# Gated cross-attention with layer norm and a ternary-weight GELU feed-forward block

A Trainium2 kernel in raw Bass, and a series of changes to it. Each change is traced through the code, then its result is given.

The kernel handles batches in groups of two: each group is normalised, projected to queries, keys and values, scored over sixteen heads in four units of four heads per batch, and projected back into `xres`; a second loop then runs the ternary feed-forward block. Queries and keys are kept as high and low 16-bit parts in `qk16`, and the sync engine's DMAs lay them out in `qk_rows`, where rows 0 to 63 feed `scores` and rows 64 to 127 feed the rough scores from which the softmax shift is taken. Buffers such as `qk16` and `qk_rows` exist once per group parity, so a group reuses what the group two before it used. Each engine runs its own instruction stream, and counted semaphores alone order the streams: `qk_moved` and `max_moved` count DMA completions in steps of 16, while `scored`, `rough_scored`, `maxT_copied` and the other semaphores of the compute engines step by 1.

## The inputs

The reference program's inputs, by name, type and shape:

~~~text
x: float32 [128, 128, 256]
ctx_768: float32 [128, 128, 192]
mask_BxS2_bf1: bool [128, 128]
g_xattn: float32 [1]
g_ffn: float32 [1]
L0_xattn_Wq: float32 [256, 256]
L0_xattn_Wk: float32 [192, 256]
L0_xattn_Wv: float32 [192, 256]
L0_xattn_Wo: float32 [256, 256]
L0_ffn_W1: float32 [1024, 256]
L0_ffn_b1: float32 [1024]
L0_ffn_W2: float32 [256, 1024]
L0_ffn_b2: float32 [256]
~~~

## The kernel

This version passes the check below. Parts that the changes do not touch are left out, as marked.

~~~python
from contextlib import ExitStack
import concourse.bass as bass
from concourse import mybir
F32 = mybir.dt.float32
F16 = mybir.dt.float16
BF16 = mybir.dt.bfloat16
I32 = mybir.dt.int32
U8 = mybir.dt.uint8
ACT = mybir.ActivationFunctionType
ALU = mybir.AluOpType
AX = mybir.AxisListType
HEADS = 16
EPS = 1e-5
NEWTON = 3
RSQRT_SEED = float(0x5F3759DF)
LN_PARTS = 5 + 3 * NEWTON
SEED_PARTS = 4
ROOT_PARTS = 2 + 4 * NEWTON
class Group:
    def __init__(self, half, parity):
        self.half, self.parity = half, parity
    def after(self, k):
        s = self.parity + k
        return Group(self.half + s // 2, s % 2)
    @property
    def n(self):
        return self.half * 2 + self.parity
    def batch(self, b):
        return self.half * 4 + (2 * self.parity + b)
def bass_gated_cross_attention_ternary_ffn(
    nc: bass.Bass, x, ctx_in, mask, g_xattn, g_ffn, wq, wk, wv, wo, w1, b1, w2, b2, out
):
    B, S, D = x.shape
    C = ctx_in.shape[2]
    FF = w1.shape[0]
    P = 128
    HD = D // HEADS
    KD = D // P
    CK = C // 2
    WS = 64.0
    T = 2 * S
    NG = B // 2
    UH = 4
    UNITS = HEADS // UH
    VW = 2 * (HD + 1)
    VH = HD + 1
    VC = 32
    SK = 64
    FB = FF // P
    QB = 4
    NQ = B // QB
    SCALE = float(HD) ** -0.5
    HR = 3 * HD
    SR = HR + 2
    RB = 64
    RK = 64
    MOVES = 5
    MAX_UNIT = 64.0
    LAG = 2
    HBUF = 4
    assert S == P and D == KD * P and CK <= P and C == 2 * CK and UH * S == 512 and B % 8 == 0 and FB % HBUF == 0
    x_v = x.rearrange("b s d -> s b d")
    out_v = out.rearrange("b s d -> s b d")
    ctx_v = ctx_in.rearrange("b s c -> s b c")
    with ExitStack() as top:
        def sem(name):
            return top.enter_context(nc.semaphore(name))
        def sb(name, shape, dt, where=top):
            return where.enter_context(nc.sbuf_tensor(name, shape, dt))
        xres = sb("xres", [P, B, D], F32)
        ident = sb("ident", [P, P], F32)
        ident16 = sb("ident16", [P, P], F16)
# ... lines 73 to 82 left out
        one = ExitStack()
        qk_rows = [None] * 2
        for p in range(2):
            qk_rows[p] = sb(f"qk_rows{p}", [P, 2, HEADS // KD, 2, KD, S], F16, one)
        wq16 = sb("wq16", [P, 2, KD, D], F16, one)
        wk16 = sb("wk16", [CK, 2, 2, D], F16, one)
# ... lines 89 to 98 left out
        QL, KH, QH, KL = range(4)
        qk16 = [sb(f"qk16_{p}", [P, 2, 4, KD, S], F16, one) for p in range(2)]
        v16_all = [sb(f"v16_{p}", [P, 2 * HEADS * VW + VC], F16, one) for p in range(2)]
        v16 = [v[:, 0:2 * HEADS * VW].rearrange("p (b h c) -> p b h c", b=2, h=HEADS) for v in v16_all]
        prob = [sb(f"prob{p}", [P, UH * S], F32, one) for p in range(UNITS)]
        wq_raw = prob[0][:].rearrange("p (k n) -> p k n", k=KD)
        wk_raw = prob[1][0:CK].rearrange("p (k n) -> p k n", k=2)
# ... lines 106 to 111 left out
        rsum = sb("rsum", [P, 2, HEADS], F32, one)
        attn = [sb(f"attn{p}", [P, HEADS, HD], F32, one) for p in range(2)]
        attnT16 = sb("attnT16", [P, 2, KD, T], F16, one)
        maskT = attn[0][:].rearrange("p h d -> p (h d)")[:, 0:P]
# ... lines 116 to 133 left out
        bank = [top.enter_context(nc.psum_tensor(f"bank{i}", [P, 512], F32)) for i in range(8)]
# ... lines 135 to 146 left out
        mask_counted = sem("mask_counted")
        mask_set = sem("mask_set")
        masks_picked, v_masked = sem("masks_picked"), sem("v_masked")
        gates_in = sem("gates_in")
        gates_set, gate_scaled = sem("gates_set"), sem("gate_scaled")
        x_in = sem("x_in")
        ctx_loaded = [sem(f"ctx_loaded{p}") for p in range(2)]
        ln_step = sem("ln_step")
        ln_ready, ln_done = sem("ln_ready"), sem("ln_done")
        seed_step, root_seeded, root_step = sem("seed_step"), sem("root_seeded"), sem("root_step")
        x_split, x_transposed, xT_copied = sem("x_split"), sem("x_transposed"), sem("xT_copied")
        ctx_split, ctx_transposed, ctxT_copied = sem("ctx_split"), sem("ctx_transposed"), sem("ctxT_copied")
        q_made, q_high, q_split = sem("q_made"), sem("q_high"), sem("q_split")
        k_made, k_high, k_split = sem("k_made"), sem("k_high"), sem("k_split")
        v_made, v_high, v_split = sem("v_made"), sem("v_high"), sem("v_split")
        qk_moved = [sem(f"qk_moved{b}") for b in range(2)]
        weights_high, weights_split = sem("weights_high"), sem("weights_split")
        rough_scored, max_taken = sem("rough_scored"), sem("max_taken")
        max_rounded, max_split = sem("max_rounded"), sem("max_split")
        max_transposed, maxT_copied = sem("max_transposed"), sem("maxT_copied")
        max_moved = [sem(f"max_moved{b}") for b in range(2)]
        scored, exp_done, prob_split = sem("scored"), sem("exp_done"), sem("prob_split")
        weighed, sums_taken, norm_done = sem("weighed"), sem("sums_taken"), sem("norm_done")
        attn_transposed, attnT_high, attnT_split = sem("attn_transposed"), sem("attnT_high"), sem("attnT_split")
        projected, x1_done = sem("projected"), sem("x1_done")
        ffn_in, b1_in, ffn_b2_in = sem("ffn_in"), sem("b1_in"), sem("ffn_b2_in")
        w_step, w_summed, w_ternary = sem("w_step"), sem("w_summed"), sem("w_ternary")
        w_transposed, wT_copied = sem("w_transposed"), sem("wT_copied")
        b2_scaled = sem("b2_scaled")
        y_step, y_ready, y_done = sem("y_step"), sem("y_ready"), sem("y_done")
        y_transposed, y_high, y_split = sem("y_transposed"), sem("y_high"), sem("y_split")
        biased = sem("biased")
        h_made, gelu_done, h_split = sem("h_made"), sem("gelu_done"), sem("h_split")
        h_used, y_added = sem("h_used"), sem("y_added")
        y_out = [sem(f"y_out{p}") for p in range(2)]
        NC_SETS = 3
        pj_halves = pj_bank[:].rearrange("p (b n) -> p b n", b=2)
        def halves_of(g, i):
            return qk16[g.parity][:, :, i].rearrange("p b m s -> p b (m s)")
        def rows_of(g, b, rows, i):
            return qk_rows[g.parity][rows, b, :, i].rearrange("d j m s -> d j (m s)")
        def move_q(sp, g, b, split, free):
            if free is not None:
                sp.wait_ge(scored, free)
            sp.wait_ge(q_split, split)
            sp.dma_start(rows_of(g, b, slice(0, HD), 0), qk16[g.parity][:, b, QH].rearrange("p m s -> p (m s)")
                         ).then_inc(qk_moved[b], 16)
        def move_k(sp, g, b, split):
            sp.wait_ge(k_split, split)
            sp.dma_start(rows_of(g, b, slice(0, HD), 1), qk16[g.parity][:, b, KH].rearrange("p m s -> p (m s)")
                         ).then_inc(qk_moved[b], 16)
            for r, i in ((HD, QL), (2 * HD, QH), (RB, KH)):
                sp.dma_start(qk_rows[g.parity][r:r + HD, b].rearrange("d j i m s -> d j (i m s)"),
                             qk16[g.parity][:, b, i:i + 2].rearrange("p i m s -> p (i m s)")).then_inc(qk_moved[b], 16)
        def move_max(sp, g, b, copied):
            sp.wait_ge(maxT_copied, copied)
            sp.dma_start(qk_rows[g.parity][HR:SR, b].rearrange("d j i m s -> d (j i m s)"), smaxT[b][:]).then_inc(max_moved[b], 16)
        def load_x(sp, half):
            sp.dma_start(xres[:, bass.ds(half * QB, QB), :], x_v[:, bass.ds(half * QB, QB), :]).then_inc(x_in, 16)
        def load_ctx(sp, g):
            sp.dma_start(ctx_sb[g.parity][:], ctx_v[:, bass.ds(g.batch(0), 2), :]).then_inc(
                ctx_loaded[g.parity], 16)
        def sp_group(sp, g, left):
            first = isinstance(g.half, int) and g.n == 0
            def held(value):
                return value if isinstance(value, int) else sp.snap(value)
            split1, split2 = held(g.n + 2), held(g.n + 3)
            scored_before = None if first else held(2 * UNITS * g.n)
            scored_b0 = held((g.n + 3) * (2 * UNITS) - 5 * UNITS)
            max_b1, max_b0 = held(g.batch(1) + 1), held(g.batch(0) + 3)
            x_past = held(g.half + 3) if g.parity == 0 else None
            if left >= 3:
                sp.wait_ge(ctx_transposed, split1)
                load_ctx(sp, g.after(3))
            if first:
                sp.wait_ge(rough_scored, UNITS + 1)
            if left >= 1:
                move_q(sp, g.after(1), 1, split1, scored_before)
                move_k(sp, g.after(1), 1, split1)
            move_max(sp, g, 1, max_b1)
            if left >= 2:
                move_q(sp, g.after(2), 0, split2, scored_b0)
            if g.parity == 0 and left >= 6:
                sp.wait_ge(ln_ready, x_past)
                load_x(sp, g.half + 3)
            if left >= 1:
                move_max(sp, g.after(1), 0, max_b0)
            if left >= 2:
                move_k(sp, g.after(2), 0, split2)
        def halves(x, part):
            return x.bitcast(F16)[:, (1, 0)[part]::2]
        def transpose_x(pe, g, tr_free):
            for busy in tr_free:
                pe.wait_ge(*busy)
            pe.wait_ge(x_split, g.n + 1)
            for part in range(2):
                for k in range(KD):
                    for b in range(2):
                        o = ((part * KD + k) * 2 + b) * S
                        last = pe.transpose(pv_bank[1][:].bitcast(F16)[:, o:o + S],
                                            halves(xln[:, b, k * P:(k + 1) * P], part), ident16[:])
            last.then_inc(x_transposed, 1)
            return [(xT_copied, g.n + 1)]
        def transpose_ctx(pe, g, tr_free):
# ... lines 251 to 261 left out
        SPLIT = ((0, 0), (0, 1), (1, 0))
        def by_batch(m):
            return pj_bank[:].rearrange("p (b m s) -> p m b s", m=KD, b=2)[:, m]
        def typed(x, part):
            return x.bitcast((BF16, F16)[part])
# ... lines 267 to 287 left out
                last.then_inc(k_made, 1)
        def project_v(pe, g, b):
            for k in range(2):
                for i, (wp, xp) in enumerate(SPLIT):
                    last = pe.matmul(pv_bank[0][:, b * D:(b + 1) * D],
                                     typed(ctxT16[g.parity][:, xp, k, b * S:(b + 1) * S], xp),
                                     wv16[:, wp, k, :], start=(k == 0 and i == 0 and b == 0),
                                     stop=(k == 1 and i == 2), skip_group_check=True)
            if b == 1:
                last.then_inc(v_made, 1)
        def rough_free(pe, g, b, u):
            n = g.batch(b) * UNITS + u
            if not (isinstance(n, int) and n < 2):
                pe.wait_ge(max_taken, n - 1)
            if u == 0:
                pe.wait_ge(qk_moved[b], 16 * MOVES * (g.n + 1))
        def rough_head(pe, g, b, u, c):
            q, k = (qk_rows[g.parity][RB:RB + RK, b, (u * UH + c) // KD, i, c % KD, :] for i in (1, 0))
            return pe.matmul(sm_bank[u % 2][:, c * S:(c + 1) * S], q, k, start=True, stop=True)
        def rough_scores(pe, g, b, u):
            rough_free(pe, g, b, u)
            for c in range(UH):
                last = rough_head(pe, g, b, u, c)
            last.then_inc(rough_scored, 1)
        max_bank = (pv_bank[1], tr_bank)
        def transpose_max(pe, g, b, tr_free):
            for busy in tr_free:
                pe.wait_ge(*busy)
            n = g.batch(b)
            pe.wait_ge(max_split, n + 1)
            pe.transpose(max_bank[b][:, 0:S // 2].bitcast(F16), smax16_all[:, b, :],
                         ident16[:]).then_inc(max_transposed, 1)
            return [(maxT_copied, n + 1)]
        def scores(pe, g, b, u, rough=None):
            n = g.batch(b) * UNITS + u
            if rough is not None:
                rough_free(pe, *rough)
            if u == 0:
                pe.wait_ge(max_moved[b], 16 * (g.n + 1))
            if not (isinstance(n, int) and n < 2):
                pe.wait_ge(exp_done, n - 1)
            for c in range(UH):
                if rough is not None:
                    made = rough_head(pe, *rough, c)
                    if c == UH - 1:
                        made.then_inc(rough_scored, 1)
                q, k = (qk_rows[g.parity][0:SK, b, (u * UH + c) // KD, i, c % KD, :] for i in (0, 1))
                last = pe.matmul(st_bank[u % 2][:, c * S:(c + 1) * S], k, q, start=True, stop=True)
            last.then_inc(scored, 1)
        def weigh(pe, g, b, u):
            n = g.batch(b)
            pe.wait_ge(prob_split, n * UNITS + (u + 1))
            if b == 0 and u == 0:
                pe.wait_ge(v_masked, g.n + 1)
# ... lines 342 to 344 left out
            for c in range(UH):
# ... lines 346 to 348 left out
                v_high = v16_all[g.parity][:, first + VH:first + VH + VC]
                high = prob[u][:].bitcast(BF16)[:, 2 * c * S + 1:2 * (c + 1) * S:2]
                low = prob[u][:].bitcast(F16)[:, 2 * c * S:2 * (c + 1) * S:2]
                pe.matmul(o, high, v_high, start=True, stop=False)
                pe.matmul(o, high, v_low, start=False, stop=False)
                last = pe.matmul(o, low, v_high, start=False, stop=True)
            last.then_inc(weighed, 1)
# ... lines 356 to 377 left out
        def pe_first(pe):
# ... lines 379 to 382 left out
            pe.matmul(st_bank[1][:, 0:B], ones[:], vmask, start=True, stop=True).then_inc(mask_counted, 1)
            g0, g1, g2 = Group(0, 0), Group(0, 1), Group(1, 0)
            pe.wait_ge(ln_done, 2)
            pv = transpose_x(pe, g0, [])
# ... lines 387 to 404 left out
            project_k(pe, g1, 0)
            for u in range(2, UNITS):
                rough_scores(pe, g0, 0, u)
            project_k(pe, g1, 1)
# ... lines 409 to 411 left out
        def pe_group(pe, g, left):
            first = isinstance(g.half, int) and g.n == 0
            second = isinstance(g.half, int) and g.n == 1
            before, g1, g2, g3 = g.after(-1), g.after(1), g.after(2), g.after(3)
            if first:
                tr, pv = [(ctxT_copied, 2)], [(maxT_copied, 1)]
# ... lines 418 to 422 left out
            if left >= 2:
                pe.wait_ge(k_split, g.n + 2)
                tr = transpose_ctx(pe, g2, tr)
                project_q(pe, g2, 0)
            scores(pe, g, 0, 1, (g1, 0, 0) if left >= 1 else None)
            if not first:
                weigh(pe, before, 1, 3)
            if left >= 2:
                project_q(pe, g2, 1)
            tr = transpose_max(pe, g, 1, tr)
            scores(pe, g, 0, 2, (g1, 0, 1) if left >= 1 else None)
            weigh(pe, g, 0, 0)
            if left >= 3:
                pv = transpose_x(pe, g3, pv)
            scores(pe, g, 0, 3, (g1, 0, 2) if left >= 1 else None)
            weigh(pe, g, 0, 1)
            if not first:
                tr = transpose_attn(pe, before, tr)
            if left >= 2:
                pe.wait_ge(q_split, g.n + 3)
                project_k(pe, g2, 0)
            scores(pe, g, 1, 0, (g1, 0, 3) if left >= 1 else None)
            weigh(pe, g, 0, 2)
            if left >= 2:
                project_k(pe, g2, 1)
            scores(pe, g, 1, 1, (g1, 1, 0) if left >= 1 else None)
            weigh(pe, g, 0, 3)
            if left >= 1:
                pv = transpose_max(pe, g1, 0, pv)
            scores(pe, g, 1, 2, (g1, 1, 1) if left >= 1 else None)
            if not first:
                tr = project_out(pe, before, tr)
            for busy in pv:
                pe.wait_ge(*busy)
            weigh(pe, g, 1, 0)
            scores(pe, g, 1, 3, (g1, 1, 2) if left >= 1 else None)
            weigh(pe, g, 1, 1)
            if left >= 1:
# ... lines 461 to 463 left out
            if left == 0:
                for u in range(2, UNITS):
                    weigh(pe, g, 1, u)
                tr = transpose_attn(pe, g, tr)
                project_out(pe, g, tr)
        def permuted(w, m):
            return w[:, m * P:(m + 1) * P].rearrange("p (d j) -> p d j", d=HD)
        def permuted_raw(raw, m):
            return raw.rearrange("p (j m d) -> p m d j", m=KD, d=HD)[:, m]
        def apply_x(act, g):
            act.wait_ge(ln_ready, g.half + 1)
            if not (isinstance(g.half, int) and g.n == 0):
                act.wait_ge(x_transposed, g.n)
            for b in range(2):
                r = 2 * g.parity + b
                act.activation(xln[:, b, :], row_of(g.batch(b)), ACT.Identity, bias=norm[:, 1, r:r + 1],
                               scale=norm[:, 0, r:r + 1]).then_inc(ln_done, 1)
        def copy_xT(act, g):
            act.wait_ge(x_transposed, g.n + 1)
            if not (isinstance(g.half, int) and g.n == 0):
                act.wait_ge(q_made, g.n)
            act.copy(xT16[:].rearrange("p i k t -> p (i k t)"), pv_bank[1][:].bitcast(F16)).then_inc(xT_copied, 1)
        def copy_ctxT(act, g):
            act.wait_ge(ctx_transposed, g.n + 1)
            if not (isinstance(g.half, int) and g.n < 2):
                act.wait_ge(v_made, g.n - 1)
            act.copy(ctxT16[g.parity][:].rearrange("p i k t -> p (i k t)"),
                     tr_bank[0:CK].bitcast(F16)).then_inc(ctxT_copied, 1)
        def high_q(act, g):
            act.wait_ge(q_made, g.n + 1)
            if not (isinstance(g.half, int) and g.n < 2):
                for b in range(2):
                    act.wait_ge(qk_moved[b], 16 * MOVES * (g.n - 1))
            act.activation(halves_of(g, QH), pj_halves, ACT.Identity, bias=0.0,
                           scale=1.0 / WS).then_inc(q_high, 1)
        def high_k(act, g):
            act.wait_ge(k_made, g.n + 1)
            act.activation(halves_of(g, KH), pj_halves, ACT.Identity, bias=0.0,
                           scale=1.0 / WS).then_inc(k_high, 1)
        def high_v(act, g):
            act.wait_ge(v_made, g.n + 1)
            if not (isinstance(g.half, int) and g.n < 2):
                act.wait_ge(weighed, 2 * UNITS * (g.n - 1))
            act.wait_ge(masks_picked, g.n + 1)
            for b in range(2):
                last = act.activation(v16[g.parity][:, b, :, VH:VH + HD],
                                      pv_bank[0][:, b * D:(b + 1) * D].rearrange("p (h d) -> p h d", h=HEADS),
                                      ACT.Identity, bias=0.0, scale=masks[g.parity][:, b:b + 1])
            last.then_inc(v_high, 1)
        def copy_maxT(act, g, b):
            n = g.batch(b)
            act.wait_ge(max_transposed, n + 1)
            if not (isinstance(g.half, int) and g.n == 0):
                act.wait_ge(max_moved[b], 16 * g.n)
            act.copy(smaxT[b][:],
                     max_bank[b][0:4 * HEADS, 0:S // 2].bitcast(F16)).then_inc(maxT_copied, 1)
        def exponentials(act, g, b, u):
            n = g.batch(b) * UNITS + u
            act.wait_ge(scored, n + 1)
            if not (isinstance(n, int) and n < UNITS):
                act.wait_ge(weighed, n - (UNITS - 1))
            act.activation(prob[u][:], st_bank[u % 2][:], ACT.Exp, bias=0.0,
                           scale=masks[g.parity][:, 2 + b:3 + b]).then_inc(exp_done, 1)
        def copy_attnT(act, g):
            act.wait_ge(attn_transposed, g.n + 1)
            if not (isinstance(g.half, int) and g.n == 0):
                act.wait_ge(projected, g.n)
            act.copy(attnT16[:, 0].rearrange("p k t -> p (k t)"), tr_bank[:]).then_inc(attnT_high, 1)
# ... lines 532 to 542 left out
        def act_first(act):
            g0, g1 = Group(0, 0), Group(0, 1)
            apply_x(act, g0)
            act.wait_ge(gates_in, 32)
# ... lines 547 to 556 left out
            copy_ctxT(act, g1)
            apply_x(act, g0.after(2))
            high_q(act, g1)
            copy_xT(act, g0.after(2))
            copy_maxT(act, g0, 0)
            high_k(act, g1)
            apply_x(act, g0.after(3))
        def act_group(act, g, left):
            first = isinstance(g.half, int) and g.n == 0
            g1, g2, g3 = g.after(1), g.after(2), g.after(3)
            before, g4 = g.after(-1), g.after(4)
            exponentials(act, g, 0, 0)
            if not first:
# ... lines 570 to 594 left out
        def ln_part(dve, i, rows, step, base, ready):
# ... lines 596 to 605 left out
            elif i == 2:
                dve.tensor_scalar(half, meanvar[:, :, 1], EPS, -0.5, ALU.add, ALU.mult)
                last = dve.tensor_scalar(t, meanvar[:, :, 1], EPS, None, ALU.add)
            elif i == 3:
                last = dve.tensor_scalar(y.bitcast(I32), t.bitcast(I32), -0.5, RSQRT_SEED, ALU.mult, ALU.add)
# ... lines 611 to 622 left out
        def row_of(batch):
            return xres[:, bass.ds(batch, 1), :].rearrange("p o d -> p (o d)")
        def norm_x(dve, half, parts):
            for i in parts:
                if i == 0:
                    dve.wait_ge(x_in, 16 * (half + 1))
                if i == LN_PARTS - 2 and not (isinstance(half, int) and half == 0):
                    dve.wait_ge(ln_done, QB * half)
                rows = [row_of(half * QB + b) for b in range(QB)] if i == 0 else ()
                ln_part(dve, i, rows, ln_step, half * (LN_PARTS - 1), ln_ready)
        def seed_x(dve, half, i):
# ... lines 634 to 645 left out
            elif i == 2:
                dve.wait_ge(seed_step, past * (SEED_PARTS - 1) + 2)
                dve.tensor_scalar(newton[:, 2, :], meanvar[:, :, 1], EPS, -0.5, ALU.add, ALU.mult)
                last = dve.tensor_scalar(newton[:, 0, :], meanvar[:, :, 1], EPS, None, ALU.add)
            else:
                dve.wait_ge(seed_step, past * (SEED_PARTS - 1) + 3)
# ... lines 652 to 679 left out
        def low_x(pool, g):
            pool.wait_ge(ln_done, 2 * (g.n + 1))
            x = xln[:].rearrange("p b d -> p (b d)")
            pool.tensor_tensor(x.bitcast(F16)[:, 0::2], x, x.bitcast(BF16)[:, 1::2], ALU.subtract).then_inc(x_split, 1)
        def low_ctx(pool, g):
            pool.wait_ge(ctx_loaded[g.parity], 16 * (g.half + 1))
            x = ctx_sb[g.parity][:].rearrange("p b c -> p (b c)")
            pool.tensor_tensor(x.bitcast(F16)[:, 0::2], x, x.bitcast(BF16)[:, 1::2], ALU.subtract).then_inc(ctx_split, 1)
        def low_attn(dve, g):
            dve.wait_ge(attnT_high, g.n + 1)
            dve.tensor_tensor(attnT16[:, 1].rearrange("p k t -> p (k t)"), tr_bank[:],
                              attnT16[:, 0].rearrange("p k t -> p (k t)"), ALU.subtract).then_inc(attnT_split, 1)
        def low_q(dve, g):
            dve.wait_ge(q_high, g.n + 1)
            dve.scalar_tensor_tensor(halves_of(g, QL), pj_halves, 1.0 / WS,
                                     halves_of(g, QH), ALU.mult,
                                     ALU.subtract).then_inc(q_split, 1)
        def low_k(dve, g):
            dve.wait_ge(k_high, g.n + 1)
            dve.scalar_tensor_tensor(halves_of(g, KL), pj_halves, 1.0 / WS,
                                     halves_of(g, KH), ALU.mult,
                                     ALU.subtract).then_inc(k_split, 1)
# ... lines 702 to 713 left out
        def pick_masks(pool, g):
            if not (isinstance(g.half, int) and g.n < 2):
                pool.wait_ge(weighed, 2 * UNITS * (g.n - 1))
            pool.tensor_tensor(masks[g.parity][:].rearrange("p (i b) -> p i b", i=2),
                               ve[:, :, bass.ds(g.batch(0), 2)],
# ... lines 719 to 723 left out
        def low_v(dve, g):
            dve.wait_ge(v_high, g.n + 1)
            for b in range(2):
                last = dve.scalar_tensor_tensor(
                    v16[g.parity][:, b, :, 0:HD],
                    pv_bank[0][:, b * D:(b + 1) * D].rearrange("p (h d) -> p h d", h=HEADS),
                    masks[g.parity][:, b:b + 1], v16[g.parity][:, b, :, VH:VH + HD], ALU.mult, ALU.subtract)
            last.then_inc(v_split, 1)
        def take_max(dve, g, b, u):
            n = g.batch(b) * UNITS + u
            dve.wait_ge(rough_scored, n + 1)
            dve.tensor_reduce(smax[:, b, u * UH:(u + 1) * UH],
                              sm_bank[u % 2][:].rearrange("p (h j) -> p h j", h=UH), AX.X,
                              ALU.max).then_inc(max_taken, 1)
        def round_max(dve, g, b):
            n = g.batch(b)
            dve.wait_ge(max_taken, (n + 1) * UNITS)
            dve.tensor_scalar(smax16[:, b, 0, :, 0], smax[:, b, :].rearrange("p (j m) -> p j m", m=KD), 1.0 / MAX_UNIT, None,
                              ALU.mult).then_inc(max_rounded, 1)
        def low_max(dve, g, b):
            n = g.batch(b)
            dve.wait_ge(max_rounded, n + 1)
            dve.scalar_tensor_tensor(smax16[:, b, 1, :, 0], smax[:, b, :].rearrange("p (j m) -> p j m", m=KD),
                                     1.0 / MAX_UNIT, smax16[:, b, 0, :, 0], ALU.mult, ALU.subtract).then_inc(max_split, 1)
        def sum_weighed(dve, g, b):
            n = g.batch(b)
            dve.wait_ge(weighed, (n + 1) * UNITS)
            pv = pv_bank[b][:].rearrange("p (h c) -> p h c", h=HEADS)
            dve.reciprocal(rsum[:, b, :], pv[:, :, HD]).then_inc(sums_taken, 1)
        def normalise(dve, g, b):
            dve.wait_ge(sums_taken, g.batch(b) + 1)
            if not (isinstance(g.half, int) and g.n == 0):
                dve.wait_ge(attn_transposed, g.n)
            pv = pv_bank[b][:].rearrange("p (h c) -> p h c", h=HEADS)
            dve.tensor_tensor(attn[b][:], pv[:, :, 0:HD], rsum[:, b, :].unsqueeze(2).to_broadcast([P, HEADS, HD]),
                              ALU.mult).then_inc(norm_done, 1)
        def add_attention(dve, g):
            dve.wait_ge(projected, g.n + 1)
            if isinstance(g.half, int) and g.n == 0:
                dve.wait_ge(gate_scaled, 1)
            rows = xres[:, bass.ds(g.batch(0), 2), :]
            dve.scalar_tensor_tensor(rows, tr_bank[:].rearrange("p (b d) -> p b d", b=2), gate_xw, rows, ALU.mult,
                                     ALU.add).then_inc(x1_done, 1)
        def dve_first(dve):
# ... lines 768 to 770 left out
            for p in range(2):
                dve.memset(qk_rows[p][32:64, :, :, 0].rearrange("p b j m s -> p (b j) (m s)"), 0.0).then_inc(pads_set, 1)
                dve.memset(v16_all[p][:], 0.0).then_inc(pads_set, 1)
            dve.wait_ge(mask_in, 16)
# ... lines 775 to 787 left out
            dve.wait_ge(gates_set, 1)
            dve.tensor_scalar(gates[:, 0:1], gates[:, 2:3], 1.0 / WS, None, ALU.mult).then_inc(gate_scaled, 1)
            low_k(dve, g0)
            norm_x(dve, 1, range(0, LN_PARTS - 2))
# ... lines 792 to 809 left out
            def norm(i):
                if left == 0:
                    norm_y(dve, Group(0, 0), (i,))
                if g.parity == 1 and left >= 6 and i < SEED_PARTS:
                    seed_x(dve, g.half + 3, i)
# ... lines 815 to 871 left out
        def low_prob(pool, g, b, u):
            n = g.batch(b) * UNITS + u
            pool.wait_ge(exp_done, n + 1)
            pool.tensor_tensor(prob[u][:].bitcast(F16)[:, 0::2], prob[u][:], prob[u][:].bitcast(BF16)[:, 1::2],
                               ALU.subtract).then_inc(prob_split, 1)
# ... lines 877 to 902 left out
        def over_groups(engine, do, apart=1):
            over_pairs(engine, do, NG // 2, apart)
        def steps(engine, do):
            over_pairs(engine, do, NQ // 2)
        def sum_weights(dve, i):
            dve.wait_ge(ffn_in, 16 * 2)
            dve.tensor_reduce(wstat[:, i:i + 1], (w1_raw, w2_raw)[i][:].rearrange("p a b -> p (a b)"), AX.X,
                              ALU.add, apply_absolute_value=True).then_inc(w_step, 1)
        def thresholds(dve):
            dve.wait_ge(w_summed, 1)
            dve.tensor_scalar(wstat[:, 2:4], h_bank[0][:, 0:2], 0.5 / float(FF * D), 0.5e-8, ALU.mult,
                              ALU.max).then_inc(w_step, 1)
            dve.wait_ge(w_step, 3)
            dve.tensor_scalar(wstat[:, 4:6], wstat[:, 2:4], -1.0, None, ALU.mult).then_inc(w_step, 1)
            dve.wait_ge(w_step, 4)
        def make_ternary(dve, i):
            raw, tern = ((w1_raw, w1_t), (w2_raw, w2_t))[i]
            flat = raw[:].rearrange("p a b -> p (a b)")
            if i:
                dve.wait_ge(w_ternary, i)
            dve.tensor_scalar(w_neg[:], flat, wstat[:, 4 + i:5 + i], None, ALU.is_lt).then_inc(w_step, 1)
            dve.wait_ge(w_step, 5 + i)
            dve.scalar_tensor_tensor(tern[:].rearrange("p a b -> p (a b)"), flat, wstat[:, 2 + i:3 + i],
                                     w_neg[:], ALU.is_gt, ALU.subtract).then_inc(w_ternary, 1)
        def scale_b2(dve):
            dve.wait_ge(ffn_b2_in, 16)
            dve.tensor_scalar(b2g[:], b2_sb[:], gate_f, None, ALU.mult).then_inc(b2_scaled, 1)
        def prepare_weights_pe(pe):
            pe.wait_ge(w_step, 2)
# ... lines 932 to 934 left out
            for i, (tern, rows, cols) in enumerate(((w1_t, FB, KD), (w2_t, KD, FB))):
# ... lines 936 to 946 left out
                if i == 0:
                    pe.wait_ge(wT_copied, 2)
                    for f in range(LAG):
                        hidden(pe, Group(0, 0), f)
        def prepare_weights_act(act):
            flat = [w1T[:, k, :] for k in range(KD)] + [
                w2T[:, 4 * q:4 * q + 4, :].rearrange("p f d -> p (f d)") for q in range(FB // 4)]
            for q, dst in enumerate(flat):
                act.wait_ge(w_transposed, q + 1)
                act.copy(dst, y_bank[0][q % 2][:].bitcast(F16)).then_inc(wT_copied, 1)
                if q == 1:
                    act.wait_ge(b1_in, 16)
                    for f in range(LAG):
                        gelu(act, Group(0, 0), f)
        def norm_y(dve, g, parts):
            for i in parts:
# ... lines 963 to 969 left out
        def apply_y(act, g, batches):
            act.wait_ge(y_ready, g.n + 1)
            if not (isinstance(g.half, int) and g.n == 0):
                act.wait_ge(y_transposed, KD * g.n)
            for b in batches:
                act.activation(yln[:, b, :], row_of(g.n * QB + b), ACT.Identity, bias=norm[:, 1, b:b + 1],
                               scale=norm[:, 0, b:b + 1]).then_inc(y_done, 1)
        def transpose_y(pe, g):
            pe.wait_ge(y_done, QB * (g.n + 1))
            for k in range(KD):
                if not (isinstance(g.half, int) and g.n == 0):
                    pe.wait_ge(y_split, KD * g.n)
                for b in range(QB):
                    last = pe.transpose(yt_bank[k][:, b * S:(b + 1) * S], yln[:, b, k * P:(k + 1) * P], ident[:])
                last.then_inc(y_transposed, 1)
        def high_y(act, g):
            for k in range(KD):
                act.wait_ge(y_transposed, KD * g.n + (k + 1))
                if k == 0 and not (isinstance(g.half, int) and g.n < 2):
                    act.wait_ge(h_made, FB * (g.n - 1))
                act.copy(y16[g.parity][:, 0, k, :], yt_bank[k][:]).then_inc(y_high, 1)
        def low_y(dve, g):
            for k in range(KD):
                dve.wait_ge(y_high, KD * g.n + (k + 1))
                dve.tensor_tensor(y16[g.parity][:, 1, k, :], yt_bank[k][:], y16[g.parity][:, 0, k, :],
                                  ALU.subtract).then_inc(y_split, 1)
# ... lines 996 to 1008 left out
        def gelu(act, g, f):
            n = g.n * FB + f
            act.wait_ge(h_made, n + 1)
            if not (isinstance(n, int) and n < HBUF):
                act.wait_ge(h_used, n - (HBUF - 1))
            act.activation(hid[f % HBUF][:], h_bank[f % 2][:], ACT.Gelu, bias=b1_sb[:, f:f + 1]).then_inc(gelu_done, 1)
        def low_h(dve, g, f):
            n = g.n * FB + f
            dve.wait_ge(gelu_done, n + 1)
            dve.tensor_tensor(hidl[f % HBUF][:], hid[f % HBUF][:], hid[f % HBUF][:].bitcast(BF16)[:, 1::2],
                              ALU.subtract).then_inc(h_split, 1)
        def second(pe, g, f):
# ... lines 1021 to 1024 left out
            for b in range(QB):
                o = y_bank[g.parity][b // 2][:, (b % 2) * D:(b % 2 + 1) * D]
                high = hid[f % HBUF][:].bitcast(BF16)[:, 2 * b * S + 1:2 * (b + 1) * S:2]
                pe.matmul(o, high, w2T[:, f, :], start=(f == 0 and b % 2 == 0), stop=False, skip_group_check=True)
                last = pe.matmul(o, hidl[f % HBUF][:, b * S:(b + 1) * S], w2T[:, f, :], start=False,
                                 stop=(f == FB - 1), skip_group_check=True)
            last.then_inc(h_used, 1)
        def pe_step(pe, g, left):
            first = isinstance(g.half, int) and g.n == 0
            for f in range(FB):
# ... lines 1035 to 1040 left out
                elif not first:
                    second(pe, g.after(-1), FB - LAG + f)
                if f == FB - 2 and left >= 1:
                    transpose_y(pe, g.after(1))
            if left == 0:
                for f in range(FB - LAG, FB):
                    second(pe, g, f)
        def act_step(act, g, left):
            first = isinstance(g.half, int) and g.n == 0
            for f in range(FB):
                if not (first and f < LAG):
                    gelu(act, g, f)
                if f in (4, 5) and left >= 1:
                    apply_y(act, g.after(1), range((f - 4) * QB // 2, (f - 3) * QB // 2))
                if f == FB - 2 and left >= 1:
                    high_y(act, g.after(1))
        def add_y(dve, g, batches):
            dve.wait_ge(h_used, FB * (g.n + 1))
# ... lines 1059 to 1066 left out
        def dve_step(dve, g, left):
            first = isinstance(g.half, int) and g.n == 0
            for f in range(FB):
                low_h(dve, g, f)
                if f < 4 and left >= 1:
                    norm_y(dve, g.after(1), (range(0, 2), range(2, 6), range(6, 10), range(10, LN_PARTS))[f])
                if f in (4, 5) and not first:
                    add_y(dve, g.after(-1), range((f - 4) * QB // 2, (f - 3) * QB // 2))
                if f == FB - 2 and left >= 1:
                    low_y(dve, g.after(1))
            if left == 0:
                add_y(dve, g, range(QB))
        def pool_step(pool, g, left):
            pool.wait_ge(y_done, QB * (g.n + 1))
            rows = xres[:, bass.ds(g.n * QB, QB), :]
            pool.tensor_tensor(rows, rows, b2g[:].unsqueeze(1).to_broadcast([P, QB, D]), ALU.add).then_inc(biased, 1)
        def sp_step(sp, g, left):
            sp.wait_ge(y_added, QB * (g.n + 1))
            sp.dma_start(out_v[:, bass.ds(g.n * QB, QB), :], ystage[g.parity][:]).then_inc(y_out[g.parity], 16)
        block = top.enter_context(nc.Block())
        @block.sync
        def _(sp):
            sp.dma_start(escale.bitcast(U8)[:, 0:S], mask).then_inc(mask_in, 16)
            load_x(sp, 0)
            load_ctx(sp, Group(0, 0))
            sp.dma_start(wq_raw, wq.rearrange("(k p) n -> p k n", p=P)).then_inc(weights_in, 16)
            sp.dma_start(wk_raw, wk.rearrange("(k p) n -> p k n", p=CK)).then_inc(weights_in, 16)
            sp.dma_start(wv_raw, wv.rearrange("(k p) n -> p k n", p=CK)).then_inc(weights_in, 16)
            sp.dma_start(wo_raw, wo.rearrange("(k p) n -> p k n", p=P)).then_inc(weights_in, 16)
            load_ctx(sp, Group(0, 1))
            sp.dma_start(gates[:, 0:1], g_xattn.partition_broadcast(P)).then_inc(gates_in, 16)
            sp.dma_start(gates[:, 1:2], g_ffn.partition_broadcast(P)).then_inc(gates_in, 16)
            sp.wait_ge(ln_ready, 1)
            load_x(sp, 1)
            sp.wait_ge(ctx_transposed, 1)
            load_ctx(sp, Group(1, 0))
            sp.wait_ge(pads_set, 4)
            sp.wait_ge(k_rows_set, 2)
            for b in range(2):
                move_q(sp, Group(0, 0), b, 1, None)
                move_k(sp, Group(0, 0), b, 1)
            sp.wait_ge(ln_ready, 2)
            load_x(sp, 2)
            sp.wait_ge(rough_scored, 1)
            move_max(sp, Group(0, 0), 0, 1)
            sp.wait_ge(k_rows_set, 4)
            move_q(sp, Group(0, 1), 0, 2, None)
            move_k(sp, Group(0, 1), 0, 2)
            over_groups(sp, sp_group, 3)
            sp.wait_ge(scored, 2 * UNITS * (NG - 1))
            sp.dma_start(w1_raw[:], w1.rearrange("(f p) d -> p f d", p=P)).then_inc(ffn_in, 16)
            sp.dma_start(w2_raw[:], w2.rearrange("(k p) f -> p k f", p=P)).then_inc(ffn_in, 16)
            sp.wait_ge(x1_done, NG)
            with nc.allow_non_contiguous_dma(reason="1024 biases, one a row"):
                sp.dma_start(b1_sb[:], b1.rearrange("(f p) -> p f", p=P)).then_inc(b1_in, 16)
            sp.dma_start(b2_sb[:], b2.partition_broadcast(P)).then_inc(ffn_b2_in, 16)
            steps(sp, sp_step)
            for p in range(2):
                sp.wait_ge(y_out[p], 16 * (NQ // 2))
        @block.gpsimd
        def _(pool):
            pool.memset(minus1[:], -1.0)
            pool.memset(one5[:], 1.5).then_inc(root_step, 1)
# ... lines 1130 to 1136 left out
            def clear_rows(p):
                pool.memset(qk_rows[p][RB:P].rearrange("p b j i m s -> p (b j i m s)"), 0.0).then_inc(k_rows_set, 1)
                pool.memset(qk_rows[p][32:64, :, :, 1].rearrange("p b j m s -> p (b j) (m s)"),
                            -MAX_UNIT).then_inc(k_rows_set, 1)
            low_ctx(pool, Group(0, 0))
            pool.wait_ge(ctx_split, 1)
            clear_rows(0)
            pool.wait_ge(k_rows_set, 2)
            low_x(pool, Group(0, 0))
            low_ctx(pool, Group(0, 1))
            pool.wait_ge(x_split, 1)
            pool.wait_ge(ctx_split, 2)
# ... lines 1149 to 1151 left out
            pool.wait_ge(mask_set, 1)
            pick_masks(pool, Group(0, 0))
            low_x(pool, Group(0, 1))
            low_ctx(pool, Group(1, 0))
            low_x(pool, Group(1, 0))
            for i in range(8):
                root_x(pool, 2, i)
# ... lines 1159 to 1162 left out
        def _(pe):
            pe_first(pe)
            over_groups(pe, pe_group, 2)
            prepare_weights_pe(pe)
            steps(pe, pe_step)
        @block.scalar
        def _(act):
            act_first(act)
            over_groups(act, act_group, 2)
            act.wait_ge(x1_done, NG)
            apply_y(act, Group(0, 0), range(QB))
            high_y(act, Group(0, 0))
            prepare_weights_act(act)
            steps(act, act_step)
        @block.vector
        def _(dve):
# ... lines 1179 to 1182 left out
            make_ternary(dve, 0)
            low_y(dve, Group(0, 0))
            make_ternary(dve, 1)
            scale_b2(dve)
            steps(dve, dve_step)
_INS = ["x", "ctx_768", "mask_BxS2_bf1", "g_xattn", "g_ffn", "L0_xattn_Wq", "L0_xattn_Wk", "L0_xattn_Wv",
        "L0_xattn_Wo", "L0_ffn_W1", "L0_ffn_b1", "L0_ffn_W2", "L0_ffn_b2"]
_OUTS = [((128, 128, 256), "float32")]
def kernel(**inputs):
# ... lines 1192 to 1197 left out
    for name in _INS:
        a = _np.ascontiguousarray(inputs[name])
        arrays[f"in_{name}_dram"] = a
        args.append(nc.dram_tensor(f"in_{name}_dram", a.shape, _mybir.dt.from_np(a.dtype), kind="ExternalInput").ap())
    for i, (shape, dtype) in enumerate(_OUTS):
        dt = _mybir.dt.from_np(_np.dtype(dtype))
        args.append(nc.dram_tensor(f"out_{i}_dram", shape, dt, kind="ExternalOutput").ap())
# ... lines 1205 to 1209 left out
~~~

## The check

Each version is built for the chip and then run in the instruction-level simulator with its race detector on. The run must end, and the outputs must be finite and agree with the reference within bounds. A version can fail by a data race (a PSUM bank conflict among them), a semaphore race, a deadlock, NaN or inf, wrong values, a read of memory that it has not written, or a refusal by the build. The simulator fills memory that was never written with NaN and refuses most reads of bytes that still belong to an earlier tile.

## Change 1, to the kernel above

~~~diff
--- before.py
+++ after.py
@@ -54,7 +54,7 @@
     SR = HR + 2
     RB = 64
     RK = 64
-    MOVES = 5
+    MOVES = 4
     MAX_UNIT = 64.0
     LAG = 2
     HBUF = 4
@@ -159,7 +159,8 @@
         q_made, q_high, q_split = sem("q_made"), sem("q_high"), sem("q_split")
         k_made, k_high, k_split = sem("k_made"), sem("k_high"), sem("k_split")
         v_made, v_high, v_split = sem("v_made"), sem("v_high"), sem("v_split")
-        qk_moved = [sem(f"qk_moved{b}") for b in range(2)]
+        rough_moved = [[sem(f"rough_moved{p}{b}") for b in range(2)] for p in range(2)]
+        qk_moved = [[sem(f"qk_moved{p}{b}") for b in range(2)] for p in range(2)]
         weights_high, weights_split = sem("weights_high"), sem("weights_split")
         rough_scored, max_taken = sem("rough_scored"), sem("max_taken")
         max_rounded, max_split = sem("max_rounded"), sem("max_split")
@@ -185,19 +186,22 @@
             return qk16[g.parity][:, :, i].rearrange("p b m s -> p b (m s)")
         def rows_of(g, b, rows, i):
             return qk_rows[g.parity][rows, b, :, i].rearrange("d j m s -> d j (m s)")
-        def move_q(sp, g, b, split, free):
+        def move_rough(sp, g, b, high):
+            sp.wait_ge(q_high, high)
+            sp.wait_ge(k_high, high)
+            sp.dma_start(qk_rows[g.parity][RB:RB + HD, b].rearrange("d j i m s -> d j (i m s)"),
+                         qk16[g.parity][:, b, KH:QH + 1].rearrange("p i m s -> p (i m s)")).then_inc(rough_moved[g.parity][b], 16)
+        def move_qk(sp, g, b, split, free):
             if free is not None:
                 sp.wait_ge(scored, free)
             sp.wait_ge(q_split, split)
-            sp.dma_start(rows_of(g, b, slice(0, HD), 0), qk16[g.parity][:, b, QH].rearrange("p m s -> p (m s)")
-                         ).then_inc(qk_moved[b], 16)
-        def move_k(sp, g, b, split):
             sp.wait_ge(k_split, split)
-            sp.dma_start(rows_of(g, b, slice(0, HD), 1), qk16[g.parity][:, b, KH].rearrange("p m s -> p (m s)")
-                         ).then_inc(qk_moved[b], 16)
-            for r, i in ((HD, QL), (2 * HD, QH), (RB, KH)):
+            for i, half in ((0, QH), (1, KH)):
+                sp.dma_start(rows_of(g, b, slice(0, HD), i), qk16[g.parity][:, b, half].rearrange("p m s -> p (m s)")
+                             ).then_inc(qk_moved[g.parity][b], 16)
+            for r, i in ((HD, QL), (2 * HD, QH)):
                 sp.dma_start(qk_rows[g.parity][r:r + HD, b].rearrange("d j i m s -> d j (i m s)"),
-                             qk16[g.parity][:, b, i:i + 2].rearrange("p i m s -> p (i m s)")).then_inc(qk_moved[b], 16)
+                             qk16[g.parity][:, b, i:i + 2].rearrange("p i m s -> p (i m s)")).then_inc(qk_moved[g.parity][b], 16)
         def move_max(sp, g, b, copied):
             sp.wait_ge(maxT_copied, copied)
             sp.dma_start(qk_rows[g.parity][HR:SR, b].rearrange("d j i m s -> d (j i m s)"), smaxT[b][:]).then_inc(max_moved[b], 16)
@@ -220,19 +224,19 @@
                 load_ctx(sp, g.after(3))
             if first:
                 sp.wait_ge(rough_scored, UNITS + 1)
+            move_max(sp, g, 1, max_b1)
             if left >= 1:
-                move_q(sp, g.after(1), 1, split1, scored_before)
-                move_k(sp, g.after(1), 1, split1)
-            move_max(sp, g, 1, max_b1)
+                move_qk(sp, g.after(1), 1, split1, scored_before)
             if left >= 2:
-                move_q(sp, g.after(2), 0, split2, scored_b0)
+                for b in range(2):
+                    move_rough(sp, g.after(2), b, split2)
             if g.parity == 0 and left >= 6:
                 sp.wait_ge(ln_ready, x_past)
                 load_x(sp, g.half + 3)
             if left >= 1:
                 move_max(sp, g.after(1), 0, max_b0)
             if left >= 2:
-                move_k(sp, g.after(2), 0, split2)
+                move_qk(sp, g.after(2), 0, split2, scored_b0)
         def halves(x, part):
             return x.bitcast(F16)[:, (1, 0)[part]::2]
         def transpose_x(pe, g, tr_free):
@@ -300,7 +304,7 @@
             if not (isinstance(n, int) and n < 2):
                 pe.wait_ge(max_taken, n - 1)
             if u == 0:
-                pe.wait_ge(qk_moved[b], 16 * MOVES * (g.n + 1))
+                pe.wait_ge(rough_moved[g.parity][b], 16 * (g.half + 1))
         def rough_head(pe, g, b, u, c):
             q, k = (qk_rows[g.parity][RB:RB + RK, b, (u * UH + c) // KD, i, c % KD, :] for i in (1, 0))
             return pe.matmul(sm_bank[u % 2][:, c * S:(c + 1) * S], q, k, start=True, stop=True)
@@ -323,6 +327,7 @@
             if rough is not None:
                 rough_free(pe, *rough)
             if u == 0:
+                pe.wait_ge(qk_moved[g.parity][b], 16 * MOVES * (g.half + 1))
                 pe.wait_ge(max_moved[b], 16 * (g.n + 1))
             if not (isinstance(n, int) and n < 2):
                 pe.wait_ge(exp_done, n - 1)
@@ -493,7 +498,8 @@
             act.wait_ge(q_made, g.n + 1)
             if not (isinstance(g.half, int) and g.n < 2):
                 for b in range(2):
-                    act.wait_ge(qk_moved[b], 16 * MOVES * (g.n - 1))
+                    act.wait_ge(rough_moved[g.parity][b], 16 * g.half)
+                    act.wait_ge(qk_moved[g.parity][b], 16 * MOVES * g.half)
             act.activation(halves_of(g, QH), pj_halves, ACT.Identity, bias=0.0,
                            scale=1.0 / WS).then_inc(q_high, 1)
         def high_k(act, g):
@@ -1103,15 +1109,17 @@
             sp.wait_ge(pads_set, 4)
             sp.wait_ge(k_rows_set, 2)
             for b in range(2):
-                move_q(sp, Group(0, 0), b, 1, None)
-                move_k(sp, Group(0, 0), b, 1)
+                move_rough(sp, Group(0, 0), b, 1)
+            for b in range(2):
+                move_qk(sp, Group(0, 0), b, 1, None)
             sp.wait_ge(ln_ready, 2)
             load_x(sp, 2)
             sp.wait_ge(rough_scored, 1)
             move_max(sp, Group(0, 0), 0, 1)
             sp.wait_ge(k_rows_set, 4)
-            move_q(sp, Group(0, 1), 0, 2, None)
-            move_k(sp, Group(0, 1), 0, 2)
+            for b in range(2):
+                move_rough(sp, Group(0, 1), b, 2)
+            move_qk(sp, Group(0, 1), 0, 2, None)
             over_groups(sp, sp_group, 3)
             sp.wait_ge(scored, 2 * UNITS * (NG - 1))
             sp.dma_start(w1_raw[:], w1.rearrange("(f p) d -> p f d", p=P)).then_inc(ffn_in, 16)
~~~

The change moves the rough-score rows in a separate `move_rough` on new `rough_moved` semaphores, merges the other four moves into `move_qk`, splits `qk_moved` by parity and reorders `sp_group`. Two things are to be checked: whether `move_rough` overwrites `qk_rows` from `RB` only after every `rough_head` of the parity's earlier group, and whether `move_max`, now first, follows the last `scores` reading rows `HR:SR`.

`move_rough` for `g.after(2)` writes rows 64 to 79 of the `qk_rows` that group `g` uses, which the eight rough units of `g` read. With n for `g.n`, it stands behind `move_max(sp, g, 1, max_b1)`, which waits for `maxT_copied` at 2n + 2. That count goes back through `max_transposed`, `max_split` and `max_rounded` to `round_max`, which waits for `max_taken` at 8(n + 1), and every `take_max` waits for its unit's `rough_scored`. All eight units have finished before the copy is issued.

`move_max(sp, g, 1, max_b1)` writes rows 48 and 49, last read by `scores` of group n - 2, whose last unit brings `scored` to 8(n - 1). For n of 2 or more, the preceding `sp_group` call has waited for exactly 8(n - 1) as `scored_before` in `move_qk`. Below 2 no earlier group has that parity.

The counts agree: for each group of its parity `rough_moved` gains 16 and `qk_moved` gains four times 16, the waits in `rough_free` and `scores` scale them by `g.half + 1`, and those in `high_q` scale both by `g.half`.

Verdict: it passes the check.

Result: the version passed the check.

## Change 2, to the kernel above

~~~diff
--- before.py
+++ after.py
@@ -54,7 +54,7 @@
     SR = HR + 2
     RB = 64
     RK = 64
-    MOVES = 5
+    MOVES = 4
     MAX_UNIT = 64.0
     LAG = 2
     HBUF = 4
~~~

The change lowers the constant `MOVES` from 5 to 4 and leaves `move_q`, `move_k` and the waits that use the constant as printed. Two things are to be checked: whether the `qk_moved[b]` count awaited in `rough_free` implies that all transfers into `qk_rows` for that group have landed, and whether the count awaited in `high_q` implies that all reads of the `qk16` buffer it overwrites have ended.

For one group and one `b`, `move_q` issues one transfer and `move_k` four, and each adds 16 to `qk_moved[b]`, 80 in all. With `MOVES` at 4, `rough_free` waits for `16 * MOVES * (g.n + 1)`, which is 64 for group 0 and `b == 0`. Any four of the five transfers reach 64. The Trainium skill's page on DMA says that completion is not in issue order per issuing engine, so the wait can pass on the first four or on the last four. The fifth one issued, with `r` equal to `RB`, fills rows 64 to 79, which `rough_head` reads straight after the wait. The count therefore does not tell which rows have landed, and the rough scores can be made from rows still in flight.

`high_q` skips its wait while `g.n < 2`. At group 2 it asks for 64 where group 0 alone adds 80, so this count alone does not imply that all reads of group 0's `qk16` have ended. That second wait lies later than the tensor engine's wait in group 0, where the count is already ambiguous.

Verdict: it fails with a semaphore race.

Result: the version failed with a semaphore race.

~~~text
SemaphoreRace: PE (I-1042) waits for semaphore $140 qk_moved0 >= 64, which can be met by SP (I-69) (incremented it to 16), SP (I-71) (incremented it to 32), SP (I-72) (incremented it to 48), SP (I-73) (incremented it to 64) and also by SP (I-71) (incremented it to 32), SP (I-72) (incremented it to 48), SP (I-73) (incremented it to 64), SP (I-74) (incremented it to 80): on hardware the wait may pass after either.
~~~

## Change 3, to the kernel above

~~~diff
--- before.py
+++ after.py
@@ -323,6 +323,7 @@
             if rough is not None:
                 rough_free(pe, *rough)
             if u == 0:
+                pe.wait_ge(qk_moved[b], 16 * MOVES * (g.n + 1))
                 pe.wait_ge(max_moved[b], 16 * (g.n + 1))
             if not (isinstance(n, int) and n < 2):
                 pe.wait_ge(exp_done, n - 1)
~~~

The change makes `scores` wait, at `u == 0`, for `qk_moved[b]` to reach `16 * MOVES * (g.n + 1)` before its existing wait on `max_moved[b]`. Two things are to be checked: whether the sync engine can issue all the moves counted without needing anything the tensor engine does after this wait, and whether that count stays a valid threshold while a later group's moves increment the same `qk_moved[b]`.

For group n the count is 80(n + 1), five transfers of 16 for each group up to n. `rough_free` waits for the same `16 * MOVES * (g.n + 1)`, and for n of 1 or more the tensor engine meets it a group earlier, where `scores` of units (0, 1) and (1, 1) carries `(g1, 0, 0)` and `(g1, 1, 0)`. Group 0's moves are issued with `free` as `None`, behind only `q_split` and `k_split` at 1 and set-up waits. The added wait needs nothing that follows it.

The next group's `move_q` waits for `scored` at 8n - 4 for batch 0 and 8n for batch 1. Those counts include units 8n - 7 and 8n - 3, whose matmuls follow the `rough_free` waits of group n. For group 0, `rough_scored` at 1 and at `UNITS + 1` does the same. At `rough_free`, then, only the counted transfers can have incremented `qk_moved[b]`, and 80(n + 1) means that all have landed. The value only grows, so the later wait is already met whatever the next group's moves add.

Verdict: it passes the check.

Result: the version passed the check.
